# A change to a kernel

A Trainium2 kernel in raw Bass. Each change is traced through the code before it is run; then its result is given, and at the end why.

## The inputs

From the reference program:

~~~python
kernel_name = 'mk_prb_d1_jaxref_r4_622d3a'
~~~

The reference program's inputs, by name, type and shape:

~~~text
L0_attn_x: float32 [4, 2048, 512]
L0_attn_Wq: float32 [512, 512]
L0_attn_Wk: float32 [512, 128]
L0_attn_Wv: float32 [512, 128]
L0_attn_Wo: float32 [512, 512]
L0_ffn_gate_w: float32 [32, 512]
L0_ffn_w_gate_up: float32 [32, 512, 704]
L0_ffn_w_down: float32 [32, 352, 512]
L0_ffn_ws_gate_up: float32 [512, 1408]
L0_ffn_ws_down: float32 [704, 512]
~~~

## The kernel

This version passes the check below. Parts that the changes do not touch are left out, as marked.

~~~python
from collections import deque
from contextlib import ExitStack
import concourse.bass as bass
from concourse import mybir
ALU = mybir.AluOpType
ACT = mybir.ActivationFunctionType
AX = mybir.AxisListType
F32 = mybir.dt.float32
F32R = mybir.dt.float32r
BF16 = mybir.dt.bfloat16
U32 = mybir.dt.uint32
ds = bass.ds
P = 128
B, S, D = 4, 2048, 512
# ... lines 15 to 18 left out
CH = 512
NT = CH // P
NC = T // CH
JC = S // CH
SCALE = HD ** -0.5
EPS = 1e-5
E, TOPK, NG, TG, CAP, I = 32, 6, 8, 3, 96, 352
# ... lines 26 to 45 left out
def carried(nc, ctx):
    def sb(name, shape, dt=F32):
        return ctx.enter_context(nc.sbuf_tensor(name, shape, dt))
    def sem(name):
        return ctx.enter_context(nc.semaphore(name))
# ... lines 51 to 54 left out
    y_sb = sb("y_sb", [P, NT, D])
    spare = rows[:, 0:8 * CH].rearrange("p (g q h s) -> p g q h s", g=2, q=2, h=2)
    return {"w_hi": w_hi[:].rearrange("p (k w) -> p k w", k=KC), "w_lo": w_lo[:].rearrange("p (k w) -> p k w", k=KC),
# ... lines 58 to 70 left out
            "qk_in": [[sem(f"qk_in{p}{c}") for c in range(JC)] for p in range(2)],
# ... lines 72 to 110 left out
def stage_a(nc, t, car):
    ctx = ExitStack()
    with ctx:
# ... lines 114 to 117 left out
        def sem(name):
            return ctx.enter_context(nc.semaphore(name))
        w_hi, w_lo, x_hi, x_lo, x_sb, xn, y_sb, ident, v_f, v_t, sil, h_sb = (
            car[n] for n in ("w_hi", "w_lo", "x_hi", "x_lo", "x_sb", "xn", "y_sb", "ident", "v_f", "v_t", "sil", "h_sb"))
# ... lines 122 to 126 left out
        before = sb("before", [P, P], BF16)
# ... lines 128 to 165 left out
        slot = sb("slot", [P, NT, TOPK], U32)
# ... lines 167 to 253 left out
        def columns(ap4, c):
            if isinstance(c, int):
                return ap4[c // JC, :, :, (c % JC) * CH:(c % JC + 1) * CH].rearrange("g p s -> p g s")
            return ap4[ds(c // JC, 1), :, :, ds((c % JC) * CH, CH)].rearrange("o g p s -> (o p) g s")
        block = ctx.enter_context(nc.Block())
        @block.sync
        def _(sp):
# ... lines 261 to 276 left out
            def body(c, nxt, nxt2):
# ... lines 278 to 301 left out
                if not nxt:
                    sp.wait_ge(acc_done, NC * NACC)
                    for part in range(JC):
# ... lines 305 to 320 left out
        def _(pool):
            pool.wait_ge(tab_init, 48)
            def store_entries(tiles):
                for i in tiles:
                    for k in range(TOPK):
                        nc.gpsimd.indirect_dma_start(
                            t["tab"], bass.IndirectOffsetOnAxis(ap=slot[:, i, k:k + 1], axis=0),
# ... lines 328 to 423 left out
        def _(dve):
# ... lines 425 to 494 left out
            def body(c, nxt, begin=False):
# ... lines 496 to 550 left out
                with nc.allow_low_precision(reason="sums of zeros and at most one 1 are exact"):
# ... lines 552 to 581 left out
                def entries():
# ... lines 583 to 586 left out
                    V.tensor_copy(slot[:], slk[:])
# ... lines 588 to 625 left out
        def _(pe):
# ... lines 627 to 644 left out
            def released(c, i):
                j = i - ACCB
                if j < 0:
                    pe.wait_ge(glu_done, c * FM + (j + NACC - FIRST_F) // 2 + 1)
                elif j == 0:
                    pe.wait_ge(l_done, c + 1)
                elif j == 1:
                    pe.wait_ge(v_done, c + 1)
                elif j <= NKV + 2:
                    pe.wait_ge(qlo_done, c * (NKV + 1) + j - 1)
                else:
                    pe.wait_ge(glu_done, c * FM + (j - FIRST_F) // 2 + 1 + FM)
# ... lines 657 to 662 left out
                        M(acc[0:E, 0, :], gw[:, k, 0:E], x_lo[:, k, :], start=False, stop=False)
                last.then_inc(acc_done, 1)
            def body(c, nxt):
                pe.wait_ge(xlo_done, c * KC + KC)
                for i, col in enumerate([C_GU, C_V] + [C_Q + g * P for g in range(NKV)] + [C_K]):
                    released(c, i)
                    if i == 0:
                        pe.wait_ge(g_lo_done, 1)
                        gate(c)
                    else:
                        pe.wait_ge(w_lo_done, split_by(col))
                        product(c, i, col, P)
                    if i == 1:
                        pe.wait_ge(l_done, c + 1)
                        pe.wait_ge(pos_read, 2 * c)
                        pe.sem_inc(pe_pass, 1)
                        for i in range(NT):
                            last = nc.tensor.transpose(smp[:, 2 * i * E:2 * (i + 1) * E], l_f[:, i * P:(i + 1) * P],
                                                       ident[0:2 * E, 0:2 * E])
                        last.then_inc(lt_psum, 1)
                    elif i == 3:
                        pe.wait_ge(v_done, c + 1)
                        pe.wait_ge(lt_read, c + 1)
                        for i in range(NT):
                            last = nc.tensor.transpose(smp[:, i * P:(i + 1) * P], v_f[:, i * P:(i + 1) * P], ident[:])
                        last.then_inc(vt_psum, 1)
                for n in range(2 * FM - 1):
                    if n == (6 if nxt else 0):
                        pe.wait_ge(mask_done, c + 1)
                        pe.wait_ge(vt_done, c + 1)
                        for i in range(NT):
                            for j in range(i + 1):
                                M(smp[:, i * E:(i + 1) * E], before[:] if j == i else ones[:], mask[:, j, :],
                                  start=(j == 0), stop=(j == i))
                        for j in range(NT):
                            last = M(smp[:, NT * E:(NT + 1) * E], ones[:], mask[:, j, :],
                                     start=(j == 0), stop=(j == NT - 1))
                        last.then_inc(pos_psum, 1)
                    released(c, FIRST_F + n)
                    pe.wait_ge(w_lo_done, split_by(C_GU + n * P))
                    product(c, FIRST_F + n, C_GU + n * P, P)
                if nxt:
                    transposes(c + 1, (0, 1))
                pe.wait_ge(w_lo_done, NPC)
                pe.wait_ge(hlo_done, c * FM + FM - 1)
                for i in range(NT):
                    if nxt and i == 2:
                        transposes(c + 1, (2, 3))
                    pe.wait_ge(ysb_done, c * NT + i + 1)
                    n = 0
                    for m in range(FM):
                        if i == 0 and m == FM - 1:
                            pe.wait_ge(hlo_done, c * FM + FM)
                        terms = ((h_hi, d_hi), (h_lo, d_hi), (h_hi, d_lo))
                        if m == FM - 1:
                            terms = ((h_hi, d_hi), (h_hi, d_lo))
                        for h, w in terms:
                            last = M(yp[:, i % 2, :], h[:, m, i * P:(i + 1) * P], w[:, m, :],
                                     start=(n == 0), stop=(m == FM - 1 and w is d_lo))
                            n += 1
                    last.then_inc(y_done, 1)
            pe.wait_ge(cst_in, 48)
            transposes(0)
            pe.wait_ge(init_v, 7)
            with pe.Fori(0, NC - 1) as c:
                body(c, True)
            body(NC - 1, False)
def maxima_pieces():
    pieces = []
    for qt in range(NKT):
        for h in range(GROUP):
            n = (qt + 1) * P
            for j in range((n + CH - 1) // CH):
                k0, w = j * CH, min(CH, n - j * CH)
                if w == P and j:
                    k0, w = k0 - P, 2 * P
                d = n - P - k0
                pieces.append((h, qt, j, k0, max(w, 2 * P), w, d if n - k0 == w else None))
    return pieces
def attention_steps():
# ... lines 743 to 749 stand in the diff
    upto[u] = n
    half = k % 2 * GROUP
    return [upto[x + 1] - upto[x] for x in range(half, half + GROUP)]
def maxima_by_step():
    first = [0]
    for x in range(2 * len(PIECES_OF_PAIR)):
        first.append(first[-1] + sum(behind_scores((x - AHEAD) % (2 * len(PIECES_OF_PAIR)))))
    assert first[-1] == len(maxima_pieces())
    return first
def block_ends():
    return [max(n for n, piece in enumerate(maxima_pieces()) if piece[1] // NT == c) for c in range(JC)]
def negate_block(dve, att, mred, c):
    n = c % JC
    V = dve
    neg, negt, mx = att["neg"], att["negt"], att["mx"]
    dve.wait_ge(att["mred_done"], mred)
    V.tensor_reduce(neg[:, c % 2, 0:GROUP * NT].rearrange("p (h q) -> p h q", q=NT),
                    mx[:].rearrange("p (h q) j -> p h q j", q=NKT)[:, :, n * NT:(n + 1) * NT, :], AX.X,
                    ALU.max, negate=True).then_inc(att["neg_done"], 1)
    dve.wait_ge(att["neg_done"], c + 1)
    if c >= 2:
        dve.wait_ge(att["c_in"], 16 * NT * (c - 1))
    V.transpose(negt[:, c % 2, :].bitcast(F32), neg[:, c % 2, :].bitcast(F32)).then_inc(att["turned"], 1)
def maxima_row(act, att, p, c):
    n = c % JC
    act.wait_ge(att["turned"], c + 1)
    act.wait_ge(att["c_in"], 16 * NT * c)
    for x in range(NT):
        row = att["qst"][p][R3:R3 + 1, n, :, :].rearrange("o h (q x r) -> o (h q) x r", x=NT, r=HD)
        act.dma_start(row[:, :, x, :].bitcast(F32),
                      att["negt"][HD * x:HD * x + GROUP * NT, c % 2, :].bitcast(F32)).then_inc(att["c_in"], 16)
def carried_to_b(nc, ctx, car):
    def sb(name, shape, dt=F32):
        return ctx.enter_context(nc.sbuf_tensor(name, shape, dt))
    def sem(name):
        return ctx.enter_context(nc.semaphore(name))
    def two(name, shape, dt=F32):
        return [sb(f"{name}{p}", shape, dt) for p in range(2)]
    return {"qst": car["qst"], "kst": car["kst"],
            "vst": two("vst", [P, NKT, HD]), "mx": sb("mx", [P, MROW, JC]), "neg": sb("neg", [P, 2, HD], F32R),
            "negt": sb("negt", [P, 2, HD], F32R), "bias": sb("bias", [P, CH]),
            "ysb": [sb(f"ysb{q}", [CAP, D]) for q in range(NQ)], "qk_in": car["qk_in"],
            "v_in": [sem("v_in0"), sem("v_in1")], "c_in": sem("c_in"), "neg_done": sem("neg_done"), "turned": sem("turned"),
            "m_done": sem("m_done"), "mred_done": sem("mred_done"), "ey_done": sem("ey_done")}
def load_v(sp, t, att, i, p):
    b = i // 2
    g = 2 * (i % 2) + p
    v = t["v"].rearrange("(b k p) (g d) -> b g p k d", p=P, k=NKT, d=HD)
    v = v[b, g] if isinstance(i, int) else v[ds(b, 1), ds(g, 1)].rearrange("o u p k d -> (o u p) k d")
    sp.dma_start(att["vst"][p][:], v).then_inc(att["v_in"][p], 16)
def stage_m(nc, t, car, att):
    ctx = ExitStack()
    with ctx:
        def sb(name, shape, dt=F32):
            return ctx.enter_context(nc.sbuf_tensor(name, shape, dt))
        def ps(name, shape):
            return ctx.enter_context(nc.psum_tensor(name, shape, F32))
        def sem(name):
            return ctx.enter_context(nc.semaphore(name))
        def two(name, shape, dt=F32):
            return [sb(f"{name}{p}", shape, dt) for p in range(2)]
        def four(name, shape, dt=F32):
            return [sb(f"{name}{q}", shape, dt) for q in range(4)]
        wgu = [car["wgu0"]] + [sb(f"wgu{q}", [P, KC, 2 * I])[:] for q in range(1, NQ)]
        wdn = [car["wdn0"]] + [sb(f"wdn{q}", [P, IC, D])[:] for q in range(1, NQ)]
        xbt = two("xbt", [P, KC, CAP])
        sil = two("silu", [CAP, I])
        hid = two("hid", [CAP, I])
        hidt = two("hidt", [P, IC, CAP])
        xb, ids, ident, y_out, w_in, x_in = (car[n] for n in ("xb", "ids", "ident", "y_out", "w_in", "x_in"))
        qst, kst, mx, neg, negt, bias, ysb = (att[n] for n in ("qst", "kst", "mx", "neg", "negt", "bias", "ysb"))
        gps, ups, yps, xtps, htps = (ps(n, [P, 512]) for n in ("gps", "ups", "yps", "xtps", "htps"))
        mps = ps("mps_m", [P, R, CH])
        cst_in = sem("cst_m")
        init_v = sem("init_m")
        xt_done = sem("xbt_psum")
        xt_read = sem("xbt_done")
        g_done = sem("g_done")
        u_done = sem("u_done")
        sil_done = sem("esil_done")
# ... lines 830 to 961 left out
                    last = M(gps[0:CAP, 0:I], xbt[q % 2][:, k, :], wgu[q][:, k, 0:I], start=(k == 0), stop=(k == KC - 1))
                last.then_inc(g_done, 1)
            def up(n):
                q = n % NQ
                for k in range(KC):
                    last = M(ups[0:CAP, 0:I], xbt[q % 2][:, k, :], wgu[q][:, k, I:2 * I], start=(k == 0), stop=(k == KC - 1))
                last.then_inc(u_done, 1)
            def turn_hidden(n):
                pe.wait_ge(hid_done, n + 1)
                for k in range(IC):
                    w = P if k < IC - 1 else IT
                    last = TR(htps[0:w, k * CAP:(k + 1) * CAP], hid[n % 2][:, k * P:k * P + w], ident[0:CAP, 0:CAP])
                last.then_inc(ht_done, 1)
            def down(n, k):
                q = n % NQ
                if k == 0:
                    pe.wait_ge(ht_read, n + 1)
                    if n:
                        pe.wait_ge(y_done, n)
                w = P if k < IC - 1 else IT
                last = M(yps[0:CAP, :], hidt[q % 2][0:w, k, :], wdn[q][0:w, k, :], start=(k == 0), stop=(k == IC - 1))
                if k == IC - 1:
                    last.then_inc(dn_done, 1)
            rows(0)
            for e in range(E):
                todo = quota(e)
                for n in todo:
                    piece(n)
                if e:
                    turn_hidden(e - 1)
                gate(e)
                up(e)
                if e < E - 1:
                    rows(e + 1)
                for k in range(IC):
                    if e:
                        down(e - 1, k)
                assert len(todo) <= R
            turn_hidden(E - 1)
            for k in range(IC):
                down(E - 1, k)
def stage_b(nc, t, car, att):
    ctx = ExitStack()
    with ctx:
        def sb(name, shape, dt=F32):
            return ctx.enter_context(nc.sbuf_tensor(name, shape, dt))
        def ps(name, shape):
            return ctx.enter_context(nc.psum_tensor(name, shape, F32))
        def sem(name):
            return ctx.enter_context(nc.semaphore(name))
        def two(name, shape, dt=F32):
            return [sb(f"{name}{p}", shape, dt) for p in range(2)]
        LAG = 2
        RP, HELD = 14, 7
        qst, kst, vst, mx, bias = (att[n] for n in ("qst", "kst", "vst", "mx", "bias"))
        psum2, num, den, rden, out, ident = (car[n] for n in ("psum2", "num", "den", "rden", "out", "ident"))
        prb = sb("prb", [P, RP, 2, CH])
        ones = sb("ones_b", [P, HD])
        wo = sb("wo", [P, KC, D])
        EL = GROUP * CH // P
        dsm = two("dsm", [P, EL])
        rsm = two("rsm", [P, EL])
        C0 = 24
        third_sum = sb("third_sum", [P, 2, 2, CH])
        sums = [*psum2, [third_sum[:, q] for q in range(2)]]
        NB = 7
        banks = ps("banks", [P, NB, CH])
        ops = ps("ops", [P, CH])
        init_v = sem("init_b")
        qk_in, v_in, c_in, m_done, mred_done = (
            att[n] for n in ("qk_in", "v_in", "c_in", "m_done", "mred_done"))
        att_out, att_done, den_done = (car[n] for n in ("att_out", "att_done", "den_done"))
        den_out = sem("den_out")
        dsm_in = sem("dsm_in")
        rsm_done = sem("rsm_done")
        rec_out = sem("rec_out")
        rden_in = sem("rden_in")
        s_done = sem("s_done")
        exp_done = sem("exp_done")
        sel_done = sem("sel_done")
# ... lines 1042 to 1047 stand in the diff
        NU = GROUP * NK
        fours = [n for n, (j, kt, r) in enumerate(steps) if r < 0 and kt % 4 == 0]
        NF = len(fours)
        ADDS = 6
        END = BG - 1
        def direct(bg, gi):
            return bg == END and fours[gi] >= NK - AHEAD + 4
        def added(bg, gi, n):
            fewer = sum(2 for g in range(gi) if direct(bg, g))
            return ADDS * (bg * NF + gi) - fewer + n
        INVERTED, SCALED = LAG + 5, LAG + 8
        diag = [n for n, (j, kt, r) in enumerate(steps) if r >= 0]
        lasts = [n for n, (j, kt, r) in enumerate(steps) if r == 3]
        def third(f, pr):
            return f + 4 + pr if f + 4 in diag else f + 3
        def fourth(f, pr):
            return f + 6 + pr if f + 4 in diag else f + 4
        def slot(bg, k, pr):
            return (2 * (NK * bg + k) + pr) % RP
        def fours_of(j):
# ... lines 1068 to 1074 stand in the diff
        first = maxima_by_step()
        def maxima(bg, k):
            if k >= NK - AHEAD:
                x = k - (NK - AHEAD)
                return [(bg + 1, n) for n in range(first[x], first[x + 1])] if bg < END else []
            x = k + AHEAD
            return [(bg, n) for n in range(first[x], first[x + 1])]
        def bank_table():
            scored = deque((n, "free", 0) for n in range(R))
            reduced = deque((n, "free", 0) for n in range(R, NB))
            held, table = [], {}
            def take(ring, item, kind, count):
                table[item] = ring.popleft()
                if item[0] == "sums":
                    bg, j = item[1:]
                    held.append((GROUP * (NK * bg + lasts[j] + LAG + 1) + 3, (table[item][0], kind, count)))
                else:
                    ring.append((table[item][0], kind, count))
            def outputs(bg, k):
                j = steps[k][0]
                if k == opened_at(bg, j):
                    take(reduced if bg < END or scored else last_ring, ("sums", bg, j), "taken", bg * JC + j + 2)
            last_ring = deque()
            for bg in range(BG):
                for k in range(NK):
                    todo = maxima(bg, k)
                    if bg == END and not todo and scored:
                        last_ring.extend(reduced)
                        last_ring.extend(scored)
                        reduced.clear()
                        scored.clear()
                    count = behind_scores(k)
                    for h in range(GROUP):
                        for wait, entry in list(held):
                            if wait <= GROUP * (NK * bg + k) + h:
                                held.remove((wait, entry))
                                (reduced if scored else last_ring).append(entry)
                        take(scored or last_ring, ("score", bg, GROUP * k + h), "scored",
                             bg * NU + GROUP * k + h + 1 + R)
                        for g, n in todo[sum(count[:h]):sum(count[:h + 1])]:
                            take(reduced, ("piece", g, n), "reduced", g * NM + n + 1 + R)
                    if k % 2:
                        for x in (k - 1 - LAG, k - LAG):
                            if bg or x >= 0:
                                outputs(bg + x // NK, x % NK)
            for x in (NK - 2, NK - 1):
                outputs(END, x)
            return table
        where = bank_table()
        def bank(*item):
            return banks[:, where[item][0], :]
        block = ctx.enter_context(nc.Block())
        @block.sync
        def _(sp):
            def store(i, p, j):
                b = i // 2
                g = 2 * (i % 2) + p
                a = t["att"]
                a = a[b, g] if isinstance(i, int) else a[ds(b, 1), ds(g, 1)].rearrange("o u p s -> (o u p) s")
                bg = 2 * i + p
                sp.wait_ge(att_done, bg * JC + j + 3)
                sp.dma_start(a[:, j * CH:(j + 1) * CH], out[j % 2][:]).then_inc(att_out, 16)
                sp.wait_ge(att_out, 16 * (bg * JC + j + 2))
            def denominators(n):
                q = n % JC % 2
                sp.wait_ge(den_done, n + 2)
                for h in range(GROUP):
                    sp.dma_start(t["den"][q, h:h + 1], den[q][HD * h:HD * h + 1, :]).then_inc(den_out, 16)
                sp.wait_ge(den_out, 16 * GROUP * (n + 1))
                sp.dma_start(dsm[q][:], t["den"][q].rearrange("h (c e) -> (h c) e", e=EL)).then_inc(dsm_in, 16)
            def reciprocals(n):
                q = n % JC % 2
                sp.wait_ge(rsm_done, n + 1)
                sp.dma_start(t["rec"][q].rearrange("h (c e) -> (h c) e", e=EL), rsm[q][:]).then_inc(rec_out, 16)
                sp.wait_ge(rec_out, 16 * n + 16)
                for h in range(GROUP):
                    sp.dma_start(rden[q][HD * h:HD * (h + 1), :],
                                 t["rec"][q, h:h + 1].to_broadcast([HD, CH])).then_inc(rden_in, 16)
            def blocks(i, p):
                n = (2 * i + p) * JC
# ... lines 1155 to 1157 left out
                denominators(n)
                if n:
                    store((n - 1) // JC // 2, (n - 1) // JC % 2, JC - 1)
                reciprocals(n)
                store(i, p, 0)
                for j in range(1, JC - 1):
                    denominators(n + j)
                    reciprocals(n + j)
                    store(i, p, j)
            sp.sem_inc(att_out, 16)
            for c in range(JC):
                load_qk(sp, t, att, 0, 1, c)
            load_v(sp, t, att, 0, 1)
            for i in range(BG // 2 - 1):
                for p in range(2):
                    blocks(i, p)
                    for c in range(JC):
                        sp.wait_ge(s_done, (2 * i + p) * NU + GROUP * (lasts[-2] + 1 + NT * (c + 1)))
                        load_qk(sp, t, att, i + 1, p, c)
                    sp.wait_ge(pv_done, (2 * i + p) * NK + NK + 8)
                    load_v(sp, t, att, i + 1, p)
            sp.dma_start(wo[:], t["w_o"].rearrange("(k p) n -> p k n", p=P)).then_inc(car["wo_in"], 16)
            blocks(BG // 2 - 1, 0)
            sp.wait_ge(s_done, (BG - 1) * NU)
            sp.dma_start(car["a_in0"].bitcast(F32), t["att"][0, :, :, 0:CH].rearrange("g p s -> p g s")
                         ).then_inc(car["a_ld0"], 16)
            blocks(BG // 2 - 1, 1)
        @block.gpsimd
        def _(pool):
            def normalize(bg, j):
                pool.wait_ge(rden_in, 16 * GROUP * (bg * JC + j + 1))
                pool.wait_ge(att_out, 16 * (bg * JC + j))
                nc.gpsimd.tensor_tensor(out[j % 2][:], num[j % 2][:], rden[j % 2][:], ALU.mult).then_inc(att_done, 1)
            def group(bg, prev):
                for k in range(NK):
                    if not prev and k == 8:
                        pool.wait_ge(att["ey_done"], E)
                        pool.wait_ge(car["y_out"], 16 * (E - 1))
                        scatter_rows(nc, t, car, att["ysb"], E - 1)
                    if steps[k][2] >= 0:
                        q0 = steps[k][2] * P
                        for pr in range(2):
                            pool.wait_ge(exp_done, bg * NU + GROUP * k + 2 * pr + 2 + R)
                            blk = prb[:, slot(bg, k, pr), :, q0:q0 + P]
                            nc.gpsimd.affine_select(out=blk, in_=blk, compare_op=ALU.is_ge, fill=0.0, base=0,
                                                    pattern=[[0, 2], [1, P]], channel_multiplier=-1).then_inc(sel_done, 1)
                    if k - SCALED in lasts:
                        normalize(bg, lasts.index(k - SCALED))
                    if prev and k == SCALED - 1:
                        normalize(bg - 1, JC - 1)
                    for gi, f in enumerate(fours):
                        G = bg * NF + gi
                        for pr in range(2):
                            acc4 = sums[G % 3][pr][:]
                            if k == f + 2:
                                pool.wait_ge(exp_done, bg * NU + GROUP * (f + 1) + 2 * pr + 2 + R)
                                pool.wait_ge(ones_done, 2 * G + pr + 1)
                                nc.gpsimd.tensor_tensor(acc4, prb[:, slot(bg, f, pr)],
                                                        prb[:, slot(bg, f + 1, pr)], ALU.add).then_inc(add_done, 1)
                            elif k == third(f, pr) or (k == fourth(f, pr) and not direct(bg, gi)):
                                n = f + 2 if k == third(f, pr) else f + 3
                                pool.wait_ge(exp_done, bg * NU + GROUP * n + 2 * pr + 2 + R)
                                pool.wait_ge(add_done, added(bg, gi, 2 * (n - f - 2) + pr + 1))
                                nc.gpsimd.tensor_tensor(acc4, acc4, prb[:, slot(bg, n, pr)],
                                                        ALU.add).then_inc(add_done, 1)
            pool.sem_inc(att_done, 2)
            pool.wait_ge(att["ey_done"], E - 1)
            pool.wait_ge(car["y_out"], 16 * (E - 2))
            scatter_rows(nc, t, car, att["ysb"], E - 2)
            group(0, False)
            for bg in range(1, BG):
                group(bg, True)
            pool.wait_ge(car["y_out"], 16 * E)
        @block.scalar
        def _(act):
            act.sem_inc(exp_done, R)
            act.sem_inc(num_done, 1)
            act.sem_inc(den_done, 1)
            def take_outputs(bg, j):
                act.wait_ge(pv_done, bg * NK + lasts[j] + 1 + 8)
# ... lines 1238 to 1245 stand in the diff
                    q0 = max(r, 0) * P
                    for back in (2,):
                        for g, n in maxima(bg, k - back) if k >= back else maxima(bg - 1, NK + k - back) if bg else []:
                            if n in ends:
                                maxima_row(act, att, g % 2, JC * g + ends.index(n))
                    ended = []
                    if k - LAG - 1 in lasts:
                        ended = [(bg, lasts.index(k - LAG - 1))]
                    if prev and k == LAG:
                        ended = [(bg - 1, JC - 1)]
                    for chunk in ended:
                        take_outputs(*chunk)
                    if not nxt and C0 <= k < C0 + 2 * KC:
                        n = (k - C0) % KC
                        if k < C0 + KC:
                            act.wait_ge(car["wo_in"], 16)
                            act.wait_ge(s_done, (BG - 1) * NU)
                            nc.scalar.activation(car["wo_hi"][:, n, :], wo[:, n, :], ACT.Copy).then_inc(car["w_hi_c"], 1)
                        else:
                            act.wait_ge(car["a_ld0"], 16)
                            nc.scalar.activation(car["a_hi0"][:, n, :], car["a_in0"][:, n, :].bitcast(F32),
# ... lines 1267 to 1272 stand in the diff
                        taken = (2, 2, 4, 4 if direct(of, gi[0]) else 6)[kk % NK - fours[gi[0]]]
                        act.wait_ge(add_done, added(of, gi[0], taken))
                    for h in range(GROUP):
                        act.wait_ge(s_done, bg * NU + GROUP * k + h + 1)
                        nc.scalar.activation(prb[:, slot(bg, k, h // 2), h % 2, q0:CH],
                                             bank("score", bg, GROUP * k + h)[:, q0:CH], ACT.Exp, scale=SCALE).then_inc(exp_done, 1)
                        for chunk in ended:
                            if h == 1:
                                take_denominators(*chunk)
                if not nxt:
                    take_outputs(bg, JC - 1)
                    take_denominators(bg, JC - 1)
            group(0, 0, True, prev=False)
            for bg in range(1, BG - 1):
                group(bg, bg % 2, True)
            group(BG - 1, 1, False)
        @block.vector
        def _(dve):
            V = nc.vector
            V.memset(ones[:], 1.0).then_inc(init_v, 1)
            def reduce(bg, n):
                h, qt, j, k0, w, wr, d = pieces[n]
                held = bank("piece", bg, n)
                dve.wait_ge(m_done, bg * NM + n + 1)
                if d is None:
                    V.tensor_reduce(mx[:, h * NKT + qt, j:j + 1], held[:, 0:wr], AX.X,
                                    ALU.max).then_inc(mred_done, 1)
                else:
                    V.tensor_tensor_reduce(held[:, 0:wr], held[:, 0:wr], bias[:, CH - wr:CH], 1.0, LOWEST,
                                           ALU.add, ALU.max, mx[:, h * NKT + qt, j:j + 1]).then_inc(mred_done, 1)
                if n in ends:
                    negate_block(V, att, bg * NM + n + 1 + R, JC * bg + ends.index(n))
            def invert(bg, j):
                dve.wait_ge(dsm_in, 16 * (bg * JC + j + 1))
                V.reciprocal(rsm[j % 2][:], dsm[j % 2][:]).then_inc(rsm_done, 1)
            def group(bg, p, nxt, prev=True):
                for k in range(NK):
                    if not nxt and C0 <= k < C0 + 2 * KC:
                        n = (k - C0) % KC
                        if k < C0 + KC:
                            dve.wait_ge(car["w_hi_c"], n + 1)
                            V.tensor_tensor(car["wo_lo"][:, n, :], wo[:, n, :], car["wo_hi"][:, n, :].bitcast(F32),
                                            ALU.subtract).then_inc(car["w_lo_c"], 1)
                        else:
                            dve.wait_ge(car["hi_first"], n + 1)
                            V.tensor_tensor(car["a_lo0"][:, n, :], car["a_in0"][:, n, :].bitcast(F32),
                                            car["a_hi0"][:, n, :].bitcast(F32), ALU.subtract).then_inc(car["lo_first"], 1)
                    for g, n in maxima(bg, k):
                        reduce(g, n)
                    if k - INVERTED in lasts:
                        invert(bg, lasts.index(k - INVERTED))
                    if prev and k == INVERTED - 1:
                        invert(bg - 1, JC - 1)
            group(0, 0, True, prev=False)
            for bg in range(1, BG - 1):
                group(bg, bg % 2, True)
            group(BG - 1, 1, False)
        @block.tensor
        def _(pe):
            M, TR = nc.tensor.matmul, nc.tensor.transpose
            def released(*item):
                _, kind, count = where[item]
                if kind == "scored":
                    pe.wait_ge(exp_done, count)
                elif kind == "reduced":
                    pe.wait_ge(mred_done, count)
                elif kind == "taken":
                    pe.wait_ge(den_done, count)
            def piece(bg, n):
                h, qt, j, k0, w, wr, d = pieces[n]
                p = bg % 2
                if h == 0 and j == 0 and qt % NT == 0:
                    pe.wait_ge(qk_in[p][qt // NT], 96 * (bg // 2) + 96)
                released("piece", bg, n)
                M(bank("piece", bg, n)[:, 0:w], qst[p][0:R3, qt // NT, h, qt % NT * P:(qt % NT + 1) * P], kst[p][0:R3, k0:k0 + w],
                  start=True, stop=True).then_inc(m_done, 1)
            pe.wait_ge(init_v, 1)
            pe.sem_inc(pv_done, 8)
            pe.sem_inc(ones_done, 6)
            def scores(bg, p, k, h):
                j, kt, r = steps[k]
                q0 = min(max(r, 0) * P, CH - 2 * P)
                u = GROUP * k + h
                if kt == 0 and h == 0:
                    pe.wait_ge(c_in, 16 * NT * (JC * bg + j + 1))
                released("score", bg, u)
                M(bank("score", bg, u)[:, q0:CH], kst[p][0:R3 + 1, kt * P:(kt + 1) * P],
                  qst[p][0:R3 + 1, j, h, q0:CH], start=True, stop=True).then_inc(s_done, 1)
            def output(bg, p, k):
                j, kt, r = steps[k]
                q0 = max(r, 0) * P
                pe.wait_ge(exp_done, bg * NU + GROUP * (k + 1) + R)
                if r >= 0:
                    pe.wait_ge(sel_done, bg * 2 * len(diag) + 2 * diag.index(k) + 2)
                if kt == 0:
                    pe.wait_ge(num_done, bg * JC + j + 1)
                for h in range(GROUP):
                    last = M(ops[HD * h:HD * (h + 1), q0:CH], vst[p][:, kt, :],
# ... lines 1371 to 1403 stand in the diff
                for k in range(NK):
                    todo, count = maxima(bg, k), behind_scores(k)
                    for h in range(GROUP):
                        scores(bg, p, k, h)
                        for g, n in todo[sum(count[:h]):sum(count[:h + 1])]:
                            piece(g, n)
                    if k % 2:
                        for x in (k - 1 - LAG, k - LAG):
                            if x >= 0:
                                output(bg, p, x)
                            elif prev:
                                output(bg - 1, 1 - p, NK + x)
                if not nxt:
                    for x in (NK - 2, NK - 1):
                        output(bg, p, x)
            def ready(bg, p):
                pe.wait_ge(v_in[p], 16 * (bg // 2) + 16)
            ready(0, 0)
            group(0, 0, True, prev=False)
            for bg in range(1, BG - 1):
                ready(bg, bg % 2)
                group(bg, bg % 2, True)
            ready(BG - 1, 1)
            group(BG - 1, 1, False)
def stage_c(nc, t, car):
    ctx = ExitStack()
    with ctx:
        def sb(name, shape, dt=F32):
            return ctx.enter_context(nc.sbuf_tensor(name, shape, dt))
        def sem(name):
            return ctx.enter_context(nc.semaphore(name))
        def two(name, shape, dt=F32):
            return [sb(f"{name}{p}", shape, dt) for p in range(2)]
        wo_hi, wo_lo = car["wo_hi"], car["wo_lo"]
        a_in = [car["a_in0"].bitcast(F32), sb("a_in1", [P, KC, CH])[:]]
        a_hi = [car["a_hi0"], sb("a_hi1", [P, KC, CH], F32R)[:]]
        a_lo = [car["a_lo0"], sb("a_lo1", [P, KC, CH], F32R)[:]]
        num, den, rden, out = (car[n] for n in ("num", "den", "rden", "out"))
        att_out, att_done, rden_done, den_done = (car[n] for n in ("att_out", "att_done", "rden_done", "den_done"))
        LAST = BG * JC - 1
        NQ = 4
        y = [sb(f"y_c{q}", [P, NT, D]) for q in range(NQ)]
        ops = ctx.enter_context(nc.psum_tensor("cps", [P, 8, D], F32))
        w_lo = car["w_lo_c"]
        a_ld = [car["a_ld0"], sem("a_ld1")]
        y_ld = [sem(f"y_ld{q}") for q in range(NQ)]
        hi_done = sem("a_hi_done")
        lo_done = sem("a_lo_done")
        o_done = sem("o_done")
        y_done = sem("yc_done")
        y_st = [sem(f"y_st{q}") for q in range(NQ)]
        sp_pass = sem("sp_pass_c")
        block = ctx.enter_context(nc.Block())
        def rows(ap, c):
            v = ap.rearrange("(c t p) d -> c p t d", p=P, t=NT)
            return v[c] if isinstance(c, int) else v[ds(c, 1)].rearrange("o p t d -> (o p) t d")
        def load_att(sp, c, p):
            a = t["att"]
            if isinstance(c, int):
                a = a[c // JC, :, :, (c % JC) * CH:(c % JC + 1) * CH].rearrange("g p s -> p g s")
            else:
                a = a[ds(c // JC, 1), :, :, ds((c % JC) * CH, CH)].rearrange("o g p s -> (o p) g s")
            sp.dma_start(a_in[p], a).then_inc(a_ld[p], 16)
        def load_base(sp, c, q):
            sp.dma_start(y[q][:], rows(t["base"][0:T, :], c)).then_inc(y_ld[q], 16)
        @block.sync
        def _(sp):
            def body(i, nxt):
                for q in range(NQ):
                    c = NQ * i + q
                    if not nxt and q == NQ - 3:
                        sp.wait_ge(att_done, LAST + 3)
                        sp.dma_start(t["att"][B - 1, NKV - 1, :, (JC - 1) * CH:S], out[LAST % 2]).then_inc(att_out, 16)
                        sp.wait_ge(att_out, 16 * (LAST + 2))
                    if nxt or q < NQ - 2:
                        sp.wait_ge(lo_done, c + 1)
                        sp.sem_inc(sp_pass, 1)
                        load_att(sp, c + 2, q % 2)
                    if nxt or q < NQ - 3:
                        sp.wait_ge(y_st[(q + 3) % NQ], 16 * i + 16)
# ... lines 1484 to 1610 left out
~~~

## The check

Each version is built for the chip and then run in the instruction-level simulator with its race detector on. The run must end, and the outputs must be finite and agree with the reference within bounds. A version can fail by a data race, a semaphore race, a deadlock, NaN or inf, wrong values, a read of memory that it has not written, or a refusal by the build. The simulator fills memory that was never written with NaN and refuses most reads of bytes that still belong to an earlier tile. The race detector takes semaphore waits and drains, with what follows from them, as order. Queue order serves between TensorE's matmuls and transposes, except in the row-tile case below; on another engine it does not order a compute instruction's write after an earlier compute instruction's read, whatever the distance. It also counts as data races, when nothing orders them, two engines on one PSUM bank and 32-partition quadrant, reads included; two matmuls from different row tiles of one tiling mode into one bank and quadrant; and two Pool instructions in which different Q7 cores both read or both write the same 16 partitions, the cores being counted from each operand's start partition. A wait on an engine's compute instruction covers its earlier compute instructions. Most reads of SBUF or PSUM bytes last written under another tensor's name are refused, padding included.

## Change 1, to the kernel above

~~~diff
--- before.py
+++ after.py
@@ -743,7 +743,7 @@
     steps = [(j, kt, kt - JC * j) for j in range(JC) for kt in range(JC * (j + 1))]
     return [(j, kt, r if r >= 0 else -1) for j, kt, r in steps]
 AHEAD = 20
-PIECES_OF_PAIR = (7, 6, 7, 9, 8, 8, 7, 9, 8, 8, 12, 6, 8, 10, 8, 7, 9, 8, 8, 7)
+PIECES_OF_PAIR = (8, 7, 8, 8, 8, 8, 9, 9, 7, 7, 11, 7, 9, 10, 8, 7, 8, 8, 8, 5)
 def behind_scores(k):
     n, u = PIECES_OF_PAIR[k // 2], 2 * GROUP
     upto = [0] + [min(((x + 1) * n + u // 2) // u, n) for x in range(u)]
@@ -1042,6 +1042,7 @@
         pv_done = sem("pv_done")
         add_done = sem("add_done")
         ones_done = sem("ones_done")
+        sums_done = sem("sums_done")
         num_done = sem("num_done")
         steps = attention_steps()
         NK = len(steps)
@@ -1068,7 +1069,7 @@
             return [gi for gi, f in enumerate(fours) if steps[f][0] == j]
         def opened_at(bg, j):
             taken = [fours[gi] + 3 for gi in fours_of(j) if direct(bg, gi)]
-            return min(taken + [lasts[j] - 3])
+            return min(taken + [lasts[j]])
         pieces = maxima_pieces()
         NM = len(pieces)
         ends = block_ends()
@@ -1238,8 +1239,7 @@
                 act.wait_ge(att_done, bg * JC + j + 1)
                 nc.scalar.activation(num[j % 2][:], ops[:], ACT.Copy).then_inc(num_done, 1)
             def take_denominators(bg, j):
-                if fours_of(j):
-                    act.wait_ge(ones_done, 2 * (bg * NF + fours_of(j)[-1]) + 2 + 6)
+                act.wait_ge(sums_done, bg * JC + j + 1)
                 nc.scalar.activation(den[j % 2][:], bank("sums", bg, j), ACT.Copy).then_inc(den_done, 1)
             def group(bg, p, nxt, prev=True):
                 for k, (j, kt, r) in enumerate(steps):
@@ -1267,6 +1267,8 @@
                                                  ACT.Copy).then_inc(car["hi_first"], 1)
                     act.wait_ge(pv_done, bg * NK + k + 1 + 8 - HELD)
                     kk = k - HELD
+                    if kk % NK in diag and (kk >= 0 or prev):
+                        act.wait_ge(sums_done, (bg + kk // NK) * JC + steps[kk % NK][0] + 1)
                     gi = [n for n, f in enumerate(fours) if f <= kk % NK < f + 4]
                     if gi and (kk >= 0 or prev):
                         of = bg - 1 if kk < 0 else bg
@@ -1371,33 +1373,40 @@
                              prb[:, slot(bg, k, h // 2), h % 2, q0:CH], start=(kt == 0), stop=(r == 3),
                              skip_group_check=True)
                 alone = any(k == fours[gi] + 3 and direct(bg, gi) for gi in fours_of(j))
-                if r >= 0 or alone:
-                    last = sum_of_step(bg, k)
-                last.then_inc(pv_done, 1)
+                if alone:
+                    sum_of_step(bg, k).then_inc(pv_done, 1)
+                else:
+                    last.then_inc(pv_done, 1)
                 if r == 3:
                     for gi in fours_of(j):
                         sum_of_four(bg, gi)
+                    for x in range(k - 3, k + 1):
+                        last = sum_of_step(bg, x)
+                    last.then_inc(sums_done, 1)
             def sum_of_step(bg, k):
                 j, kt, r = steps[k]
                 q0 = max(r, 0) * P
-                opens = k == opened_at(bg, j)
+                opens = k == (opened_at(bg, j) if fours_of(j) else lasts[j] - 3) and k != lasts[j]
                 if opens:
                     released("sums", bg, j)
                 dps = bank("sums", bg, j)
                 for h in range(GROUP):
                     last = M(dps[HD * h:HD * (h + 1), q0:CH], ones[:],
-                             prb[:, slot(bg, k, h // 2), h % 2, q0:CH], start=opens, stop=(r == 3 and not fours_of(j)),
+                             prb[:, slot(bg, k, h // 2), h % 2, q0:CH], start=opens, stop=(r == 3),
                              skip_group_check=True)
                 return last
             def sum_of_four(bg, gi):
                 j = steps[fours[gi]][0]
+                opens = gi == fours_of(j)[0] and opened_at(bg, j) == lasts[j]
+                if opens:
+                    released("sums", bg, j)
                 dps = bank("sums", bg, j)
                 for pr in range(2):
                     pe.wait_ge(add_done, added(bg, gi, (ADDS - 2 if direct(bg, gi) else ADDS) - 1 + pr))
                     for hh in range(2):
                         h = 2 * pr + hh
                         last = M(dps[HD * h:HD * (h + 1), :], ones[:], sums[(bg * NF + gi) % 3][pr][:, hh, :],
-                                 start=False, stop=(gi == fours_of(j)[-1]), skip_group_check=True)
+                                 start=opens, stop=False, skip_group_check=True)
                     last.then_inc(ones_done, 1)
                 return last
             def group(bg, p, nxt, prev=True):
~~~

### Trace

1. Hunks.
 - `PIECES_OF_PAIR` gets new counts of maxima pieces per pair of steps.
 - A semaphore `sums_done` is added.
 - `opened_at` moves from `lasts[j] - 3` to `lasts[j]`. It decides when the table takes a bank for ("sums", bg, j).
 - `take_denominators` now waits on `sums_done`.
 - The ACT loop gains a `sums_done` wait before it reuses a diagonal step's `prb` slot.
 - `output` defers the diagonal `sum_of_step` calls to r == 3, after the fours. `pv_done` rides on the PV matmul unless `alone`.
 - The start, stop and `released` rules change in `sum_of_step` and `sum_of_four`.

2. Geometry. `attention_steps` gives j=0: k 0-3; j=1: 4-11; j=2: 12-23; j=3: 24-39. So NK=40, lasts=[3,11,23,39], diag={0-3, 8-11, 20-23, 36-39} and fours=[4,12,16,24,28,32]. `direct` holds only at END for f >= 24.

3. Does the new tuple sum to the piece count? The first ten are 8+7+8+8+8+8+9+9+7+7=79. The last ten are 11+7+9+10+8+7+8+8+8+5=81, so the total is 160. `maxima_pieces` gives 4 heads × 4×(1+2+3+4)=160. The assert `first[-1] == len(maxima_pieces())` holds.

4. Do the maxima blocks still finish in time? The block ends are 15, 47, 95 and 159. Counting from k=20: 11, 18, so piece 15 falls in pair 11 (k 22-23). Then 27, 37, 45, 52, so 47 falls in pair 15 (k 30-31). Then 60, 68, 76, 81, and in the next group 89, 96, so 95 falls in pair 1 (k 2-3). Then 104, 112, 120, 128, 137, 146, 153, 160, so 159 falls in pair 9 (k 18-19). ACT's `maxima_row` comes two steps later, at k <= 21 for block 3. Scores wait for `c_in` at k=0, 4, 12 and 24. Every row is issued before its need.

5. Stage M runs pieces up to first[20], now 81 where it was 83. The body of `quota` is left out. Blocks 0 and 1 (ends 15 and 47) lie below 81, and block 2 (95) lies above it, in both versions. About 2.5 pieces per expert leaves `len(todo) <= R` plausible; the deciding line is not printed.

6. Does each sums bank get opened once, at the place the table takes it?
 - j=0: `opened_at`=3, taken in outputs(bg,3). In `output` for k=3, x runs 0..3. `opens` is k == lasts[0]-3 == 0 and k != 3, true at x=0, where q0=0 covers the full width. Steps 1 to 3 accumulate.
 - j=1, not END: `opened_at`=11. `sum_of_step` has k == 11 and k != 11, never true. `sum_of_four` with gi=0 opens.
 - j=2: gi=1 opens (f=12) and gi=2 accumulates.
 - END, j=3: `taken`=[27,31,35], so `opened_at`=27. Step 27 is `alone` and opens; `sum_of_four` sees 27 != 39 and accumulates.

 Each has a matching `released("sums", bg, j)`.

7. Does start=True on several matmuls of one `sum_of_four` wipe earlier sums? The four matmuls write dps[HD*h:HD*(h+1)] for h=0..3. GROUP·HD fills 128 partitions, so each h is its own 32-partition quadrant. The Trainium skill's PSUM page says a first matmul clears bits for the bank in the quadrants it writes, so each quadrant is cleared exactly once. The later narrow writes (q0=128, 256, 384) have bits set by the full-width opener and add. All contract over 128 partitions, so there is one row tile.

8. Is the sum complete? For j=1, non-END: the four covers steps 4-7 and `sum_of_step` covers 8-11. For END j=3: each direct four adds three steps, with steps 27, 31 and 35 alone, then 36-39. Nothing is lost or doubled. The stop on the last step covers only columns 384 on, as j=0 already did in the removed expression; the groups carry `skip_group_check`.

9. Can ACT overwrite a `prb` slot still to be read by the deferred sums? Slots repeat every 7 steps (RP=14). Exp at k overwrites kk=k-7. For kk in diag the new wait is sums_done >= (bg + kk//NK)*JC + j + 1. First trip k=7: kk=0, value 1. Middle k=27, kk=20: 4bg+3. Wrap k=3, kk=-4: kk%40=36, kk//40=-1, value 4(bg-1)+4. `sums_done` is raised once per chunk, by the last matmul of x=k, and the tensor-engine page says matmuls complete in order. All diagonal reads are covered. Pool's `affine_select` finishes before `output` through `sel_done`. Non-diagonal slots keep the `add_done` and `pv_done` waits; the alone steps put `pv_done` after the sum.

10. Does that wait deadlock? With d the first diagonal step of a chunk, exp d+7 needs output(d+3). As d+3 is odd, it is issued at PE step d+5, after scores d+5, which need only earlier exps. For j=3 the output at 39 is issued at k=1 of the next group, and ACT waits at k=3. The fours in that output need Pool's `fourth`, at 22/23 or 38/39. Those need exps no later than the chunk's own last step, because the select at that k waits for it. No cycle. For the first group, `(kk >= 0 or prev)` skips the negative kk.

11. Does Pool block on `ones_done`? At f+2 it needs the four G-3 summed. G for f=4 needs f=24 of the previous group, issued at PE k=1 against Pool k=6. For f=32 it needs f=16, issued at PE k=25 against Pool k=34. Both come earlier.

12. Bank reuse. A sums bank is `held` until step lasts+3, h=3. ACT copies it at step lasts+3 after the exp of h=1, and its new owner waits `den_done` bg*JC+j+2, which with the initial 1 means this chunk's copy. PE's scores for h=1 precede the waiting item, so ACT can advance. Sums are opened at PE step lasts+2, so the bank is out only briefly and two sums never overlap. At END from k=20, `todo` is empty and the rings merge into `last_ring`. Sums j=2 is taken at k=25 and j=3 at k=29, and each entry keeps its own kind and count. Below k=20 no pair has fewer than 7 pieces, so no step is empty and the merge does not come early.

13. `take_denominators` waits bg*JC+j+1, raised after all fours and steps, so the PSUM read follows every write. `take_outputs` waits `pv_done`, now raised by the last PV matmul into `ops`; the following sums write another bank. `den` reuse stays under the `att_done` wait in `take_outputs`, which comes earlier on ACT.

14. Weighing: no fault was found. The riskiest new access is the deferred read of diagonal `prb` slots. It is closed by `act.wait_ge(sums_done, (bg + kk // NK) * JC + steps[kk % NK][0] + 1)`. The residual risk is the unseen stage M quota. The forecast is that the version passes.

Verdict before the run: it passes the check (chance of passing: 88 in 100).

### Result

The version passed the check. It also gave the right result on a Trainium2 chip.

## Why change 1 passed

A near version produced NaN or inf:

~~~text
NonfiniteError: y_sb has 18 nonfinite elements, 0.0274658203125%
~~~

From that version to this one:

~~~diff
--- before.py
+++ after.py
@@ -744,5 +744,5 @@
     return [(j, kt, r if r >= 0 else -1) for j, kt, r in steps]
 AHEAD = 20
-PIECES_OF_PAIR = (7, 6, 7, 9, 8, 8, 7, 9, 8, 8, 12, 6, 8, 10, 8, 7, 9, 8, 8, 7)
+PIECES_OF_PAIR = (8, 7, 8, 8, 8, 8, 9, 9, 7, 7, 11, 7, 9, 10, 8, 7, 8, 8, 8, 5)
 def behind_scores(k):
     n, u = PIECES_OF_PAIR[k // 2], 2 * GROUP
@@ -1387,5 +1387,5 @@
                 j, kt, r = steps[k]
                 q0 = max(r, 0) * P
-                opens = k == (lasts[j] - 3 if not fours_of(j) else opened_at(bg, j))
+                opens = k == (opened_at(bg, j) if fours_of(j) else lasts[j] - 3) and k != lasts[j]
                 if opens:
                     released("sums", bg, j)
~~~

The easiest break is which matmul opens the denominator bank. `opened_at` now returns `lasts[j]` for most chunks, and the last diagonal step covers only columns `q0:CH` with q0 = 384. If it started the bank, it would discard what the fours and the three earlier diagonal steps had put there.

`and k != lasts[j]` forbids that. For chunks 1 and 2, and 3 except in the last group, `opens = gi == fours_of(j)[0] and opened_at(bg, j) == lasts[j]` opens at full width in the first four instead. Chunk 0 opens at `lasts[j] - 3`, and chunk 3 of the last group at step 27.

The near version lacked that clause, so step 11, for instance, ran with start=True after its four. By the PSUM page, `first_mm` clears the bits and overwrites the written elements. Columns 384 to 511 then kept only the last diagonal block's sum. Where those exponentials are tiny, the reciprocal is huge and its product with `num` can overflow; that is the likely path to "18 nonfinite elements". The message names `y_sb`; the percentage implies 65536 elements, the size of a [P, CH] view, likely `out`, but that aliasing is not printed. The two `PIECES_OF_PAIR` tuples both sum to 160 and only move pieces.

The trace in hindsight. Step 6 decided it: "k == 11 and k != 11, never true" is exactly the clause the near version lacked, though step 14 ranked the `prb` reuse as riskier.

Step 12 is false in "Sums are opened at PE step lasts+2, so the bank is out only briefly": chunk 3 of the last group opens through step 27, at PE step 29, and stays out to the end. The same step gives k=29 itself. Step 10's "at 22/23 or 38/39" omits f=4, whose `fourth` falls at 10/11; the argument there still holds.

Step 5 rested on the left-out body of `quota`; the pass settles that doubt for this version. The run on a chip gave the right result as well.

To carry over. When an accumulation's opening matmul is moved, trace for every chunk which matmul has start=True, and check that it comes first in its bank and quadrant.
